# A change to a kernel

A Trainium2 kernel in raw Bass. Each change is traced through the code before it is run; then its result is given, and at the end why.

## The reference

~~~python
import numpy as np
import jax
import jax.numpy as jnp
def _softmax(x, axis=-1):
    return jax.nn.softmax(x, axis=axis)
def _gelu(x):
    return jax.nn.gelu(x, approximate=True)
def _silu(x):
    return jax.nn.silu(x)
def _sigmoid(x):
    return jax.nn.sigmoid(x)
def _layernorm(x, axis=-1, eps=1e-5):
    m = jnp.mean(x, axis=axis, keepdims=True)
    v = jnp.var(x, axis=axis, keepdims=True)
    return (x - m) / jnp.sqrt(v + eps)
def _scatter_add(tgt, idx, src, axis=0):
    return tgt.at[idx].add(src)
def _segment_sum(src, seg, n):
    return jax.ops.segment_sum(src, seg, n)
kernel_name = 'mk_adj_preln_d1_adj_256_011546'
def setup_inputs(seed: int = 0):
    np.random.seed(seed)
    _w = jnp.asarray
    def _rec_inputs():
        import jax
        import jax.numpy as jnp
        _gk = jax.random.key(seed)
        x = -0.0005207 + 1.001 * jax.random.normal(jax.random.fold_in(_gk, 1), (8, 2048, 256), jnp.float32)
        _a = jax.random.bernoulli(jax.random.fold_in(_gk, 2), 0.00195312, (8, 2048, 2048))
        adj = _a.astype(jnp.int32)
        return x, adj
    x, adj = _rec_inputs()
    def _L0_gnn_setup():
        import jax, jax.numpy as jnp
        import numpy as np
        ALPHA = 0.2
        MASK_FILL = -9000000000000000.0
        key = jax.random.key(seed)
        k1, k2, k3, k4 = jax.random.split(key, 4)
        bs, N, fin, fout = (4, 2048, 256, 256)
        h = jax.random.normal(k1, (bs, N, fin), dtype=jnp.float32)
        attn_mask = jax.random.randint(k2, (bs, N, N), 0, 2, dtype=jnp.int32)
        W = jax.random.normal(k3, (fin, fout), dtype=jnp.float32) * 0.0884
        a = jax.random.normal(k4, (2 * fout, 1), dtype=jnp.float32) * 0.105
        return {'h': h, 'attn_mask': attn_mask, 'W': W, 'a': a}
    _L0_gnn_all = _L0_gnn_setup()
    _L0_gnn_in = {k: v for k, v in _L0_gnn_all.items() if k in ('W', 'a', )}
    del _L0_gnn_all
    return {
        "x": x,
        "adj": adj,
        "L0_gnn_W": _L0_gnn_in["W"],
        "L0_gnn_a": _L0_gnn_in["a"],
    }
def reference(x, adj, L0_gnn_W, L0_gnn_a):
    import jax
    import jax.numpy as jnp
    def _L0_gnn_ref(h, attn_mask, W, a):
        import jax, jax.numpy as jnp
        import numpy as np
        ALPHA = 0.2
        MASK_FILL = -9000000000000000.0
        fout = W.shape[1]
        Wh = jnp.einsum('bnf,fo->bno', h, W)
        a1 = a[:fout, 0]
        a2 = a[fout:, 0]
        f1 = Wh @ a1
        f2 = Wh @ a2
        e = f1[:, :, None] + f2[:, None, :]
        e = jnp.where(e >= 0, e, ALPHA * e)
        attention = jnp.where(attn_mask > 0, e, MASK_FILL)
        attention = jax.nn.softmax(attention, axis=1)
        h_prime = jnp.einsum('bij,bjo->bio', attention, Wh)
        return jax.nn.elu(h_prime)
    h = jnp.maximum(_layernorm(x, axis=-1), 0.0)
    x = x + _L0_gnn_ref(h, adj, L0_gnn_W, L0_gnn_a)
    return x
_drawn_inputs = setup_inputs
def setup_inputs(seed=0):
    import zlib
    import numpy as np
    out = dict(_drawn_inputs(seed))
    spreads = {}
    factors = {}
    for name, (base, spread) in spreads.items():
        noise = np.random.default_rng([zlib.crc32(name.encode()), seed]).standard_normal(out[name].shape)
        drawn = base * np.exp(spread * noise) if base else spread * noise
        out[name] = jnp.asarray(drawn.astype(out[name].dtype))
    for name, factor in factors.items():
        out[name] = (out[name] * factor).astype(out[name].dtype)
    return out
~~~

## The kernel

This version passes the check below. Lines that stand in the diff are not repeated here, as marked.

~~~python
from contextlib import ExitStack
from math import log
import concourse.bass as bass
from concourse import mybir
ALU = mybir.AluOpType
ACT = mybir.ActivationFunctionType
AX_X = mybir.AxisListType.X
F32 = mybir.dt.float32
F16 = mybir.dt.float16
BF16 = mybir.dt.bfloat16
I32 = mybir.dt.int32
ABSMAX = bass.bass_isa.ReduceOp.absmax
P = 128
ALPHA = 0.2
EPS = 1e-5
NOT_AN_EDGE = 2.0 ** 56
P_BITS = 14
W_TOP = 16.0
def graph_attention(nc, x, adj, W, a, out):
    B, N, F = x.shape
    FO = W.shape[1]
    C = N // P
    HALF = N // 2
    NB = HALF // P
    G = C // 2
# ... lines 26 to 31 stand in the diff
            return ctx.enter_context(nc.sbuf_tensor(name, shape, dt))
        def psum(name, shape, dt):
            return ctx.enter_context(nc.psum_tensor(name, shape, dt))
        def sem(name):
            return ctx.enter_context(nc.semaphore(name))
        raw = sb("raw", [P, 2, C, P], I32)
        neg = sb("neg", [P, 2, C, P], BF16)
        f1_row = sb("f1_row", [P, N], F32)
        f1_row_leaky = sb("f1_row_leaky", [P, N], F32)
        prob = sb("prob", [P, 2, N], F32)
        direct = sb("direct", [P, 2, 2, HALF], F16)
        stored = sb("stored", [P, 2, G, 2, HALF], F16)
        wh = sb("wh", [P, C, FO], F32)
        v = sb("v", [P, C, 2, FO], F16)
        part = sb("part", [P, NB, FO], F32)
        z_direct = sb("z_direct", [P, NB, FO], F32)
# ... lines 48 to 61 stand in the diff
        w_nat = w_flat.rearrange("p (k o) -> p k o", k=KC)
        a_row = a_flat.rearrange("p (s o) -> p s o", s=2)
        w_cat = prob[:, 1, 0:KC * FW].rearrange("p (k o) -> p k o", k=KC)
        w_hi = sb("w_hi", [P, KC, FW], F16)
        w_lo = sb("w_lo", [P, KC, FW], F16)
        tops = sb("tops", [P, 8], F32)
        stats = sb("stats", [P, 2, 6], F32)
# ... lines 69 to 74 stand in the diff
        total = sb("total", [P, 2], F32)
        inv_total = sb("inv_total", [P, 2], F32)
        acc = psum("acc", [P, NB, FO], F32)
        acc_st = psum("acc_st", [P, 512], F32)
        tp = psum("tp", [P, 2, 512], F32)
        pre = psum("pre", [P, 512], F32)
# ... lines 81 to 93 stand in the diff
        w_max_all = sem("w_max_all")
        w_ready = sem("w_ready")
        neg_ready = sem("neg_ready")
        tp_ready = sem("tp_ready")
        half_ready = sem("half_ready")
        row_scores = sem("row_scores")
        shift_ready = sem("shift_ready")
        prob_ready = sem("prob_ready")
        hi_direct = sem("hi_direct")
        hi_stored = sem("hi_stored")
        lo_direct = sem("lo_direct")
        lo_stored = sem("lo_stored")
        inv_ready = sem("inv_ready")
        v_hi = sem("v_hi")
        v_ready = sem("v_ready")
        direct_done = sem("direct_done")
        stored_done = sem("stored_done")
        part_ready = sem("part_ready")
        z_stored = sem("z_stored")
        z_direct_ready = sem("z_direct_ready")
        z_relu = sem("z_relu")
        z_exp = sem("z_exp")
        elu_ready = sem("elu_ready")
        y_ready = sem("y_ready")
        stats_s = sem("stats_s")
# ... lines 119 to 124 stand in the diff
        ht_ready = sem("ht_ready")
# ... lines 126 to 139 stand in the diff
        LAST = B * C - 1
        def walk(eng, step):
            for j in range(-1, C):
                step(-1, j, -C + j)
            for j in range(C - 1):
                step(0, j, j)
            with eng.Fori(1, B - 1) as b:
                for j in range(-1, C - 1):
                    step(b, j, C + j)
            for j in range(-1, C):
                step(B - 1, j, LAST + 1 - C + j)
            for j in range(C):
                step(B, j, LAST + 1 + j)
        def chunk(s):
            return 0 <= s <= LAST
        def wait(eng, sem, count):
# ... lines 156 to 161 stand in the diff
            r = (NB + i if i < NB else i - NB) * P
            return b - 1, slice(r, r + P)
        def h_prime(i):
            return z_st[:, i % R, :] if i < NB else z_direct[:, i - NB, :]
        block = ctx.enter_context(nc.Block())
        @block.sync
        def _(sp):
            sp.dma_start(w_nat, W.rearrange("(k p) o -> p k o", p=P)).then_inc(w_in, 16)
            sp.dma_start(a_flat,
                         a.rearrange("o one -> one o").to_broadcast([P, 2 * FO])).then_inc(w_in, 16)
            def step(b, j, s):
                t = C * b + j
                if chunk(s + 17):
                    wait(sp, xn_ready, t + 16)
                    c = j + 17
                    sp.dma_start(x_in[:, c % 2, :], x[b + c // C, c % C * P:(c % C + 1) * P, :]
                                 ).then_inc(x_in_s[c % 2], 16)
                if chunk(s + 2):
                    wait(sp, neg_ready, t + 1)
                    c = j + 2
# ... lines 182 to 203 stand in the diff
                t = C * b + j
                def make_wh():
                    pe.wait_ge(ht_ready, t + 16)
                    if s == -15:
                        pe.wait_ge(w_ready, 1)
                    h = h_t[:, (j + 15) % 2]
                    terms = [(h_hilo, w, k) for h_hilo, w in ((0, w_hi), (0, w_lo), (1, w_hi)) for k in range(KC)]
                    for m, (part_h, w, k) in enumerate(terms):
# ... lines 212 to 249 stand in the diff
                    pe.wait_ge(lo_stored, t - 1 - q)
                    if s - 1 > G:
                        if 1 <= ju <= G:
                            pe.wait_ge(z_stored, G * (b + (j - 1) // C - 1) + ju)
                        elif ju == 0:
                            pe.wait_ge(part_ready, G * (b + (j - 1) // C))
                        else:
                            pe.wait_ge(part_ready, G * (b + (j - 1) // C) + ju - G)
                    for c in range(G):
                        p_st = stored[:, group, c]
                        v_c = v[:, group * G + c]
                        rows = slice(q * P, (q + 1) * P)
                        nc.tensor.matmul(acc_st[:, 0:FO], p_st[:, 0, rows], v_c[:, 0, :], start=(c == 0), stop=False)
                        nc.tensor.matmul(acc_st[:, 0:FO], p_st[:, 0, rows], v_c[:, 1, :], start=False, stop=False)
# ... lines 264 to 269 stand in the diff
                    ju = (j - 1) % C
                    pe.wait_ge(lo_direct, t)
                    pe.wait_ge(v_ready, t)
                    if ju == 0:
                        wait(pe, z_direct_ready, b + (j - 1) // C)
                    p_d = direct[:, ju % 2]
                    for m in range(NB):
                        rows = slice(m * P, (m + 1) * P)
                        nc.tensor.matmul(acc[:, m, :], p_d[:, 0, rows], v[:, ju, 0, :],
                                         start=(ju == 0 and m % 2 == 0), stop=False, skip_group_check=True)
                        nc.tensor.matmul(acc[:, m, :], p_d[:, 0, rows], v[:, ju, 1, :],
                                         start=False, stop=False, skip_group_check=True)
                        last = nc.tensor.matmul(acc[:, m, :], p_d[:, 1, rows], v[:, ju, 0, :],
                                                start=False, stop=(ju == C - 1), skip_group_check=True)
                    last.then_inc(direct_done, 1)
                if chunk(s + 16):
                    pe.wait_ge(xn_ready, t + 17)
                    wait(pe, wh_ready, t + 16)
                    if s == -16:
                        pe.wait_ge(ident_f, 1)
                    for k in range(KC):
                        last = nc.tensor.transpose(pre[:, k * P:(k + 1) * P], xn[:, j % 2, k * P:(k + 1) * P], ident[:])
                    last.then_inc(xt_ready, 1)
            walk(pe, step)
        @block.scalar
        def _(act):
            def step(b, j, s):
                t = C * b + j
                if chunk(s + 15):
                    act.wait_ge(xt_ready, t + 16)
# ... lines 300 to 317 stand in the diff
                    wait(act, inv_ready, t - 1)
                    nc.scalar.activation(prob[:, j % 2, :], prob[:, j % 2, :], ACT.Exp, scale=-1.0,
                                         bias=shift[:, j % 2:j % 2 + 1],
                                         accum_out=total[:, j % 2:j % 2 + 1]).then_inc(prob_ready, 1)
                if chunk(s):
                    act.wait_ge(prob_ready, t + 1)
                    wait(act, direct_done, t - 1)
                    nc.scalar.copy(direct[:, j % 2, 0, :], prob[:, j % 2, 0:HALF]).then_inc(hi_direct, 1)
                    if j % G == 0:
                        wait(act, stored_done, t - G)
                    nc.scalar.copy(stored[:, j % C // G, j % G, 0, :], prob[:, j % 2, HALF:N]).then_inc(hi_stored, 1)
                if chunk(s + 15):
                    act.wait_ge(wh_ps, t + 16)
                    act.wait_ge(f_ready, t + 16)
                    wait(act, v_ready, t)
                    nc.scalar.activation(wh[:, (j + 15) % C, :], pre[:, 0:FO], ACT.Copy, scale=2.0 ** P_BITS
                                         ).then_inc(wh_ready, 1)
                if j == 1 and s >= C:
                    act.wait_ge(direct_done, C * b)
                    nc.scalar.activation(z_direct[:].rearrange("p m o -> p (m o)"), acc[:].rearrange("p m o -> p (m o)"),
                                         ACT.Copy, scale=k_out).then_inc(z_direct_ready, 1)
                if chunk(s - 1) and s - 1 >= G and (j - 1) % C >= G:
# ... lines 340 to 348 stand in the diff
            links = [0]
            def link(ins):
                links[0] += 1
                ins.then_inc(set_v, 1)
                dve.wait_ge(set_v, links[0])
            dve.wait_ge(w_in, 32)
            nc.vector.scalar_tensor_tensor(out=w_abs, in0=w_flat, scalar=-1.0, in1=w_flat, op0=ALU.mult,
                                           op1=ALU.max)
            link(nc.vector.scalar_tensor_tensor(out=a_abs, in0=a_flat, scalar=-1.0, in1=a_flat, op0=ALU.mult,
                                                op1=ALU.max))
            nc.vector.reduce_max(tops[:, 0:1], w_abs, AX_X).then_inc(w_max, 1)
            link(nc.vector.reduce_max(tops[:, 1:2], a_abs, AX_X))
            dve.wait_ge(w_max_all, 1)
            link(nc.vector.tensor_scalar(tops[:, 2:3], tops[:, 1:2], 1e-30, None, ALU.max))
            link(nc.vector.tensor_scalar(tops[:, 3:4], tops[:, 7:8], 1e-30, None, ALU.max))
            link(nc.vector.reciprocal(tops[:, 0:2], tops[:, 2:4]))
            link(nc.vector.tensor_scalar(tops[:, 4:5], tops[:, 1:2], W_TOP, None, ALU.mult))
            link(nc.vector.tensor_scalar(tops[:, 5:6], tops[:, 3:4], 2.0 ** -P_BITS / W_TOP, None, ALU.mult))
            link(nc.vector.tensor_scalar(tops[:, 6:7], tops[:, 3:4], tops[:, 2:3], None, ALU.mult))
            link(nc.vector.tensor_scalar(tops[:, 6:7], tops[:, 6:7], -1.0 / W_TOP, None, ALU.mult))
            link(nc.vector.tensor_scalar(a_flat, a_flat, tops[:, 0:1], None, ALU.mult))
            link(nc.vector.tensor_scalar(w_cat[:, :, 0:FO], w_nat, tops[:, 4:5], None, ALU.mult))
            for k in range(KC):
                for side in range(2):
                    link(nc.vector.tensor_tensor(w_abs[:, 0:FO], w_cat[:, k, 0:FO], a_row[:, side, :], ALU.mult))
                    link(nc.vector.reduce_sum(w_cat[:, k, FO + side:FO + side + 1], w_abs[:, 0:FO], AX_X))
            link(nc.vector.tensor_scalar(w_cat[:, :, FO + 1:FW], w_cat[:, :, FO + 1:FW], 1.0 - ALPHA, None, ALU.mult))
            link(nc.vector.tensor_copy(w_hi[:], w_cat))
            nc.vector.tensor_tensor(w_lo[:], w_cat, w_hi[:], ALU.subtract).then_inc(w_ready, 1)
            def step(b, j, s):
                t = C * b + j
                def take_f():
                    dve.wait_ge(wh_ps, t + 16)
                    nc.vector.tensor_scalar(f12[:, (j + 15) % C, :], pre[:, FO:FW], k_f, None, ALU.mult
                                            ).then_inc(f_ready, 1)
                def split_h():
                    dve.wait_ge(ht_hi, t + 16)
# ... lines 386 to 412 stand in the diff
                                                   ).then_inc(row_scores, 1)
                if chunk(s + 15) and j != 0:
                    split_h()
                if chunk(s):
                    dve.wait_ge(row_scores, t + 1)
                    for h in range(2):
                        half = slice(h * HALF, (h + 1) * HALF)
                        dve.wait_ge(tp_ready, 2 * t + h + 1)
                        dve.sem_inc(passed_dve, 1)
# ... lines 422 to 469 stand in the diff
                        dve.wait_ge(part_ready, G * (b - 1) + i + 1)
# ... lines 471 to 494 stand in the diff
            nc.gpsimd.partition_all_reduce(tops[:, 7:8], tops[:, 0:1], P, ABSMAX).then_inc(w_max_all, 1)
            pool.wait_ge(const_ready, 1)
            def step(b, j, s):
                t = C * b + j
                c = j + 17
                if chunk(s + 17):
                    pool.wait_ge(var_s, t + 18)
                    wait(pool, xn_ready, t + 16)
                    nc.gpsimd.tensor_tensor(rstd[:, c % 2:c % 2 + 1], var_eps[:, c % 2:c % 2 + 1], minus_half[:],
                                            ALU.pow).then_inc(rstd_s, 1)
                if chunk(s):
                    pool.wait_ge(hi_direct, t + 1)
                    wait(pool, direct_done, t - 1)
                    nc.gpsimd.tensor_tensor(direct[:, j % 2, 1, :], prob[:, j % 2, 0:HALF], direct[:, j % 2, 0, :],
                                            ALU.subtract).then_inc(lo_direct, 1)
                    st = stored[:, j % C // G, j % G]
                    pool.wait_ge(hi_stored, t + 1)
                    nc.gpsimd.tensor_tensor(st[:, 1, :], prob[:, j % 2, HALF:N], st[:, 0, :], ALU.subtract
# ... lines 513 to 520 stand in the diff
    import numpy as np
    import concourse.bacc as bacc
    from concourse.bass_utils import run_bass_kernel_spmd
    nc = bacc.Bacc("TRN2", target_bir_lowering=False, num_devices=1)
    arrays, args = {}, []
    for name, value in (("x", x), ("adj", adj), ("W", L0_gnn_W), ("a", L0_gnn_a)):
        value = np.ascontiguousarray(value)
        arrays[f"in_{name}"] = value
        args.append(nc.dram_tensor(f"in_{name}", value.shape, mybir.dt.from_np(value.dtype), kind="ExternalInput").ap())
    y = nc.dram_tensor("out", args[0].shape, F32, kind="ExternalOutput").ap()
    graph_attention(nc, *args, y)
    result = run_bass_kernel_spmd(nc, [arrays], core_ids=[0])
    return result.results[0]["out"]
~~~

## The check

Each version is built for the chip and then run in the instruction-level simulator with its race detector on. The run must end, and the outputs must be finite and agree with the reference within bounds. A version can fail by a data race, a semaphore race, a deadlock, NaN or inf, wrong values, a read of memory that it has not written, or a refusal by the build. The simulator fills memory that was never written with NaN and refuses most reads of bytes that still belong to an earlier tile.

## Change 1, to the kernel above

~~~diff
--- before.py
+++ after.py
@@ -26,6 +26,7 @@
     KC = F // P
     FW = FO + 2
     R = 4
+    RY = 8
     assert F == FO == 256 and C == 16 and NB == 8 and G == 8
     with ExitStack() as ctx:
         def sb(name, shape, dt):
@@ -48,14 +49,10 @@
         z_st = sb("z_st", [P, R, FO], F32)
         elu = sb("elu", [P, R, FO], F32)
         x_in = sb("x_in", [P, 2, F], F32)
-        y = sb("y_st", [P, R, FO], F32)
+        y = sb("y", [P, RY, FO], F32)
         xn = sb("xn", [P, 2, F], F32)
         h_t = sb("h_t", [P, 2, 2, KC, P], F16)
         f12 = sb("f12", [P, C, 2], F32)
-        f1_rest = sb("f1_rest", [P, 2, C], F32)
-        f1_cols = sb("f1_cols", [P, 3, C], BF16)
-        f1_parts = sb("f1_parts", [3 * C, P], BF16)
-        pick = sb("pick", [3 * C, C, P], BF16)
         ident = sb("ident", [P, P], F32)
         ident_b = sb("ident_b", [P, P], BF16)
         w_flat, w_abs, a_flat, a_abs = (prob[:, 0, i * 512:(i + 1) * 512] for i in range(4))
@@ -69,6 +66,7 @@
         mv = sb("mv", [P, 2, 2], F32)
         var_eps = sb("var_eps", [P, 2], F32)
         rstd = sb("rstd", [P, 2], F32)
+        offset = sb("offset", [P, 2], F32)
         minus_half = sb("minus_half", [P, 1], F32)
         top = sb("top", [P, 2, 2], F32)
         shift = sb("shift", [P, 2], F32)
@@ -81,13 +79,12 @@
         tp_b = [tp[:, h, :].bitcast(BF16) for h in range(2)]
         raw_in = [sem(f"raw_in{i}") for i in range(2)]
         x_in_s = [sem(f"x_in_s{i}") for i in range(2)]
-        x_res_in = [sem(f"x_res_in{i}") for i in range(R)]
-        y_out = [sem(f"y_out{i}") for i in range(R)]
+        x_res_in = [sem(f"x_res_in{i}") for i in range(RY)]
+        y_out = [sem(f"y_out{i}") for i in range(RY)]
         w_in = sem("w_in")
         ident_0 = sem("ident_0")
         ident_f = sem("ident_f")
         ident_ready = sem("ident_ready")
-        pick_ready = sem("pick_ready")
         const_ready = sem("const_ready")
         set_v = sem("set_v")
         w_max = sem("w_max")
@@ -119,6 +116,7 @@
         mv_s = sem("mv_s")
         var_s = sem("var_s")
         rstd_s = sem("rstd_s")
+        offset_s = sem("offset_s")
         xn_ready = sem("xn_ready")
         xt_ready = sem("xt_ready")
         ht_hi = sem("ht_hi")
@@ -126,14 +124,10 @@
         wh_ps = sem("wh_ps")
         f_ready = sem("f_ready")
         wh_ready = sem("wh_ready")
-        f1_chain = sem("f1_chain")
-        f1_tp = sem("f1_tp")
-        f1_parts_ready = sem("f1_parts_ready")
         f1_piece = sem("f1_piece")
         f1_row_ready = sem("f1_row_ready")
-        f1_scaled = sem("f1_scaled")
+        f1_leaky = sem("f1_leaky")
         passed_dve = sem("passed_dve")
-        passed_pe = sem("passed_pe")
         passed_sp = sem("passed_sp")
         k_out = tops[:, 5:6]
         k_f = tops[:, 6:7]
@@ -156,6 +150,9 @@
             if not isinstance(count, int) or count > 0:
                 eng.wait_ge(sem, count)
         BEGUN = {**{q + 1: [q] for q in range(7)}, 8: [7, 8], 9: [9, 10], 10: [11], 11: [12], 12: [13], 13: [14, 15]}
+        STORES = {j: BEGUN.get(j - 2, []) for j in range(-1, C)}
+        STORES[C - 2] = BEGUN[C - 4] + BEGUN[C - 3]
+        STORES[C - 1] = []
         def begun(j, s):
             return BEGUN.get(j, []) if s >= C else []
         def output_rows(b, i):
@@ -182,22 +179,19 @@
                     sp.dma_start(raw[:, c % 2], adj[b + c // C].rearrange("(c p) j -> p c j", p=P)[
                         :, :, c % C * P:(c % C + 1) * P]).then_inc(raw_in[c % 2], 16)
                 for i in begun(j, s):
-                    if i >= R:
-                        sp.wait_ge(y_out[i % R], 16 * (R * (b - 1) + i // R))
-                        sp.sem_inc(passed_sp, 1)
+                    sp.wait_ge(y_out[i % RY], 16 * (C // RY * (b - 1) + i // RY + 1))
+                    sp.sem_inc(passed_sp, 1)
                     bo, rows = output_rows(b, i)
-                    sp.dma_start(y[:, i % R, :], x[bo, rows, :]).then_inc(x_res_in[i % R], 16)
-                for i in begun(j - 1, s):
+                    sp.dma_start(y[:, i % RY, :], x[bo, rows, :]).then_inc(x_res_in[i % RY], 16)
+                for i in STORES[j] if s >= C else []:
                     sp.wait_ge(y_ready, C * (b - 1) + i + 1)
                     bo, rows = output_rows(b, i)
-                    sp.dma_start(out[bo, rows, :], y[:, i % R, :]).then_inc(y_out[i % R], 16)
-                if s >= C and j == C - 2:
-                    for i in range(R):
-                        sp.wait_ge(y_out[i], 16 * R * b)
-                    sp.sem_inc(passed_sp, 1)
+                    sp.dma_start(out[bo, rows, :], y[:, i % RY, :]).then_inc(y_out[i % RY], 16)
+            for i in range(RY):
+                sp.sem_inc(y_out[i], 16)
             walk(sp, step)
-            for i in range(R):
-                sp.wait_ge(y_out[i], 16 * R * B)
+            for i in range(RY):
+                sp.wait_ge(y_out[i], 16 * (C // RY * B + 1))
         @block.tensor
         def _(pe):
             def step(b, j, s):
@@ -212,38 +206,7 @@
                         last = nc.tensor.matmul(pre[:, 0:FW], h[:, part_h, k, :], w[:, k, :],
                                                 start=(m == 0), stop=(m == len(terms) - 1))
                     last.then_inc(wh_ps, 1)
-                if chunk(s + 15) and j == 0:
-                    make_wh()
-                if j == 0 and chunk(s):
-                    pe.wait_ge(f1_chain, 5 * (b + 1))
-                    wait(pe, half_ready, 2 * t)
-                    if s == 0:
-                        pe.wait_ge(pick_ready, 1)
-                    pe.wait_ge(ident_ready, 1)
-                    pe.sem_inc(passed_pe, 1)
-                    nc.tensor.transpose(tp_b[0][0:3 * C, 0:P], f1_cols[:].rearrange("p s c -> p (s c)"),
-                                        ident_b[:]).then_inc(f1_tp, 1)
-                    pe.wait_ge(f1_parts_ready, b + 1)
-                    for piece in range(4):
-                        if piece >= 2:
-                            pe.wait_ge(f1_scaled, 4 * b + piece - 1)
-                        for m in range(4):
-                            last = nc.tensor.matmul(tp[:, piece % 2, m * P:(m + 1) * P], pick[:, 4 * piece + m, :],
-                                                    f1_parts[:], start=True, stop=True)
-                        last.then_inc(f1_piece, 1)
-                if chunk(s):
-                    pe.wait_ge(neg_ready, t + 1)
-                    if s == 0:
-                        pe.wait_ge(ident_ready, 1)
-                    for h in range(2):
-                        wait(pe, half_ready, 2 * (t - 1) + h + 1)
-                        if j == 0:
-                            pe.wait_ge(f1_scaled, 4 * b + 3 + h)
-                        for m in range(NB):
-                            last = nc.tensor.transpose(tp_b[h][:, m * P:(m + 1) * P], neg[:, j % 2, h * NB + m, :],
-                                                       ident_b[:])
-                        last.then_inc(tp_ready, 1)
-                if G <= s - 1 <= LAST + G:
+                def store_block():
                     ju = (j - 1) % C
                     q = ju % G
                     group = (ju // G + 1) % 2
@@ -264,6 +227,44 @@
                         last = nc.tensor.matmul(acc_st[:, 0:FO], p_st[:, 1, rows], v_c[:, 0, :], start=False,
                                                 stop=(c == G - 1))
                     last.then_inc(stored_done, 1)
+                def spread_f1(piece):
+                    for m in range(4):
+                        last = nc.tensor.matmul(tp[:, piece % 2, m * P:(m + 1) * P],
+                                                f12[:, 4 * piece + m, 0:1].to_broadcast([P, P]), ident[:],
+                                                start=True, stop=True)
+                    last.then_inc(f1_piece, 1)
+                if j == 0 and chunk(s):
+                    pe.wait_ge(f_ready, t + 12)
+                    wait(pe, half_ready, 2 * t)
+                    if s == 0:
+                        pe.wait_ge(ident_f, 1)
+                    spread_f1(0)
+                    spread_f1(1)
+                if chunk(s + 15) and j == 0:
+                    make_wh()
+                if j == 0 and chunk(s):
+                    pe.wait_ge(f1_row_ready, 4 * b + 1)
+                    spread_f1(2)
+                if G <= s - 1 <= LAST + G and j == 0:
+                    store_block()
+                if j == 0 and chunk(s):
+                    pe.wait_ge(f_ready, t + 16)
+                    pe.wait_ge(f1_row_ready, 4 * b + 2)
+                    spread_f1(3)
+                if chunk(s):
+                    pe.wait_ge(neg_ready, t + 1)
+                    if s == 0:
+                        pe.wait_ge(ident_ready, 1)
+                    for h in range(2):
+                        wait(pe, half_ready, 2 * (t - 1) + h + 1)
+                        if j == 0:
+                            pe.wait_ge(f1_row_ready, 4 * b + 3 + h)
+                        for m in range(NB):
+                            last = nc.tensor.transpose(tp_b[h][:, m * P:(m + 1) * P], neg[:, j % 2, h * NB + m, :],
+                                                       ident_b[:])
+                        last.then_inc(tp_ready, 1)
+                if G <= s - 1 <= LAST + G and j != 0:
+                    store_block()
                 if chunk(s + 15) and j != 0:
                     make_wh()
                 if chunk(s - 1):
@@ -300,18 +301,40 @@
                     wait(act, wh_ps, t + 14)
                     nc.scalar.activation(h_t[:, (j + 15) % 2, 0].rearrange("p k c -> p (k c)"), pre[:, 0:F], ACT.Relu
                                          ).then_inc(ht_hi, 1)
+                def copy_f1(piece):
+                    act.wait_ge(f1_piece, 4 * b + piece + 1)
+                    nc.scalar.copy(f1_row[:, piece * 512:(piece + 1) * 512], tp[:, piece % 2, :]
+                                   ).then_inc(f1_row_ready, 1)
+                if j == 0 and chunk(s):
+                    copy_f1(0)
+                    copy_f1(1)
                 for i in begun(j - 1, s):
                     if i >= R:
                         act.wait_ge(y_ready, C * (b - 1) + i - R + 1)
                     if i < NB:
                         act.wait_ge(z_stored, G * (b - 1) + i + 1)
                     nc.scalar.activation(elu[:, i % R, :], h_prime(i), ACT.Relu, scale=-1.0).then_inc(z_relu, 1)
+                for i in begun(j - 1, s):
+                    act.wait_ge(z_relu, C * (b - 1) + i + 1)
+                    nc.scalar.activation(elu[:, i % R, :], elu[:, i % R, :], ACT.Exp, scale=-1.0).then_inc(z_exp, 1)
+                if chunk(s - 1):
+                    ju = (j - 1) % C
+                    act.wait_ge(inv_ready, t)
+                    act.wait_ge(wh_ready, t)
+                    if ju % G == 0:
+                        wait(act, stored_done, t - 1 - G)
+                    nc.scalar.activation(v[:, ju, 0, :], wh[:, ju, :], ACT.Copy, scale=inv_total[:, ju % 2:ju % 2 + 1]
+                                         ).then_inc(v_hi, 1)
                 if j == 0 and chunk(s):
-                    for piece in range(4):
-                        cols = slice(piece * 512, (piece + 1) * 512)
-                        act.wait_ge(f1_piece, 4 * b + piece + 1)
-                        nc.scalar.copy(f1_row[:, cols], tp[:, piece % 2, :]).then_inc(f1_row_ready, 1)
-                        nc.scalar.mul(f1_row_leaky[:, cols], tp[:, piece % 2, :], ALPHA).then_inc(f1_scaled, 1)
+                    copy_f1(2)
+                if chunk(s + 16):
+                    c = j % 2
+                    act.wait_ge(offset_s, t + 17)
+                    wait(act, xt_ready, t + 15)
+                    nc.scalar.activation(xn[:, c, :], x_in[:, c, :], ACT.Identity, scale=rstd[:, c:c + 1],
+                                         bias=offset[:, c:c + 1]).then_inc(xn_ready, 1)
+                if j == 0 and chunk(s):
+                    copy_f1(3)
                 if chunk(s):
                     act.wait_ge(half_ready, 2 * t + 2)
                     act.wait_ge(shift_ready, t + 1)
@@ -340,9 +363,6 @@
                     act.wait_ge(stored_done, t - G)
                     nc.scalar.activation(part[:, (j - 1) % G, :], acc_st[:, 0:FO], ACT.Copy, scale=k_out
                                          ).then_inc(part_ready, 1)
-                for i in begun(j - 1, s):
-                    act.wait_ge(z_relu, C * (b - 1) + i + 1)
-                    nc.scalar.activation(elu[:, i % R, :], elu[:, i % R, :], ACT.Exp, scale=-1.0).then_inc(z_exp, 1)
             walk(act, step)
         @block.vector
         def _(dve):
@@ -386,27 +406,59 @@
                     nc.vector.scalar_tensor_tensor(out=h_t[:, (j + 15) % 2, 1].rearrange("p k c -> p (k c)"), in0=pre[:, 0:F],
                                                    scalar=0.0, in1=h_t[:, (j + 15) % 2, 0].rearrange("p k c -> p (k c)"),
                                                    op0=ALU.max, op1=ALU.subtract).then_inc(ht_ready, 1)
-                if j == 0 and chunk(s + 15):
-                    split_h()
-                if j == 0 and chunk(s):
-                    take_f()
-                    dve.wait_ge(f_ready, t + 16)
-                    f1 = f12[:, :, 0]
-                    nc.vector.tensor_copy(f1_cols[:, 0, :], f1).then_inc(f1_chain, 1)
-                    dve.wait_ge(f1_chain, 5 * b + 1)
-                    nc.vector.tensor_tensor(f1_rest[:, 0, :], f1, f1_cols[:, 0, :], ALU.subtract).then_inc(f1_chain, 1)
-                    dve.wait_ge(f1_chain, 5 * b + 2)
-                    nc.vector.tensor_copy(f1_cols[:, 1, :], f1_rest[:, 0, :]).then_inc(f1_chain, 1)
-                    dve.wait_ge(f1_chain, 5 * b + 3)
-                    nc.vector.tensor_tensor(f1_rest[:, 1, :], f1_rest[:, 0, :], f1_cols[:, 1, :], ALU.subtract
-                                            ).then_inc(f1_chain, 1)
-                    dve.wait_ge(f1_chain, 5 * b + 4)
-                    nc.vector.tensor_copy(f1_cols[:, 2, :], f1_rest[:, 1, :]).then_inc(f1_chain, 1)
-                    dve.wait_ge(f1_tp, b + 1)
-                    nc.vector.tensor_copy(f1_parts[:], tp_b[0][0:3 * C, 0:P]).then_inc(f1_parts_ready, 1)
+                def statistics():
+                    c = (j + 17) % 2
+                    dve.wait_ge(x_in_s[c], 16 * (C // 2 * b + (j + 17) // 2 + 1))
+                    wait(dve, offset_s, t + 16)
+                    nc.vector.bn_stats(stats[:, c, :], x_in[:, c, :]).then_inc(stats_s, 1)
+                def aggregate():
+                    c = (j + 17) % 2
+                    dve.wait_ge(stats_s, t + 18)
+                    dve.sem_inc(passed_dve, 1)
+                    nc.vector.bn_aggr(mv[:, c, :], stats[:, c, :]).then_inc(mv_s, 1)
+                def add_eps():
+                    c = (j + 17) % 2
+                    dve.wait_ge(mv_s, t + 18)
+                    nc.vector.tensor_scalar(var_eps[:, c:c + 1], mv[:, c, 1:2], EPS, None, ALU.add).then_inc(var_s, 1)
+                def make_mask():
+                    j1 = j + 1
+                    dve.wait_ge(raw_in[j1 % 2], 16 * (C // 2 * b + j1 // 2 + 1))
+                    wait(dve, tp_ready, 2 * t)
+                    nc.vector.tensor_scalar(neg[:, j1 % 2], raw[:, j1 % 2], 0.0, NOT_AN_EDGE, ALU.is_le, ALU.mult
+                                            ).then_inc(neg_ready, 1)
+                def split_v():
+                    ju = (j - 1) % C
+                    dve.wait_ge(v_hi, t)
+                    nc.vector.scalar_tensor_tensor(out=v[:, ju, 1, :], in0=wh[:, ju, :],
+                                                   scalar=inv_total[:, ju % 2:ju % 2 + 1],
+                                                   in1=v[:, ju, 0, :], op0=ALU.mult, op1=ALU.subtract
+                                                   ).then_inc(v_ready, 1)
+                if chunk(s - 1):
+                    dve.wait_ge(prob_ready, t)
+                    ju = (j - 1) % 2
+                    wait(dve, v_ready, t - 2)
+                    nc.vector.reciprocal(inv_total[:, ju:ju + 1], total[:, ju:ju + 1]).then_inc(inv_ready, 1)
+                if j == 0:
+                    if chunk(s + 15):
+                        split_h()
+                    if chunk(s + 17):
+                        statistics()
+                    if chunk(s + 15):
+                        take_f()
+                    if chunk(s + 17):
+                        aggregate()
+                    if chunk(s - 1):
+                        split_v()
+                    if chunk(s + 17):
+                        add_eps()
+                    if chunk(s + 1):
+                        make_mask()
+                if chunk(s) and j == 0:
+                    dve.wait_ge(f1_row_ready, 4 * (b + 1))
+                    nc.vector.tensor_scalar(f1_row_leaky[:], f1_row[:], ALPHA, None, ALU.mult).then_inc(f1_leaky, 1)
                 if chunk(s):
                     if j == 0:
-                        dve.wait_ge(f1_scaled, 4 * (b + 1))
+                        dve.wait_ge(f1_leaky, b + 1)
                     wait(dve, lo_stored, t - 1)
                     nc.vector.scalar_tensor_tensor(out=prob[:, j % 2, :], in0=f1_row[:], scalar=f12[:, j % C, 1:2],
                                                    in1=f1_row_leaky[:], op0=ALU.add, op1=ALU.min
@@ -422,48 +474,23 @@
                         nc.vector.tensor_tensor_reduce(
                             out=prob[:, j % 2, half], in0=tp_b[h], in1=prob[:, j % 2, half], scale=1.0, scalar=3.0e38,
                             op0=ALU.add, op1=ALU.min, accum_out=top[:, j % 2, h:h + 1]).then_inc(half_ready, 1)
+                if j != 0:
+                    if chunk(s + 15):
+                        take_f()
+                    if chunk(s - 1):
+                        split_v()
+                if chunk(s):
                     dve.wait_ge(half_ready, 2 * t + 2)
                     nc.vector.tensor_scalar(shift[:, j % 2:j % 2 + 1], top[:, j % 2, 0:1], top[:, j % 2, 1:2],
                                             P_BITS * log(2.0), ALU.min, ALU.add).then_inc(shift_ready, 1)
-                if chunk(s - 1):
-                    dve.wait_ge(prob_ready, t)
-                    ju = (j - 1) % C
-                    nc.vector.reciprocal(inv_total[:, ju % 2:ju % 2 + 1], total[:, ju % 2:ju % 2 + 1]
-                                         ).then_inc(inv_ready, 1)
-                    dve.wait_ge(inv_ready, t)
-                    dve.wait_ge(wh_ready, t)
-                    if ju % G == 0:
-                        wait(dve, stored_done, t - 1 - G)
-                    inv = inv_total[:, ju % 2:ju % 2 + 1]
-                    nc.vector.tensor_scalar(v[:, ju, 0, :], wh[:, ju, :], inv, None, ALU.mult).then_inc(v_hi, 1)
-                    dve.wait_ge(v_hi, t)
-                    nc.vector.scalar_tensor_tensor(out=v[:, ju, 1, :], in0=wh[:, ju, :], scalar=inv,
-                                                   in1=v[:, ju, 0, :], op0=ALU.mult, op1=ALU.subtract
-                                                   ).then_inc(v_ready, 1)
-                if chunk(s + 15) and j != 0:
-                    take_f()
-                c = j + 17
-                if chunk(s + 17):
-                    dve.wait_ge(x_in_s[c % 2], 16 * (C // 2 * b + c // 2 + 1))
-                    wait(dve, rstd_s, t + 16)
-                    nc.vector.bn_stats(stats[:, c % 2, :], x_in[:, c % 2, :]).then_inc(stats_s, 1)
-                    dve.wait_ge(stats_s, t + 18)
-                    dve.sem_inc(passed_dve, 1)
-                    nc.vector.bn_aggr(mv[:, c % 2, :], stats[:, c % 2, :]).then_inc(mv_s, 1)
-                    dve.wait_ge(mv_s, t + 18)
-                    nc.vector.tensor_scalar(var_eps[:, c % 2:c % 2 + 1], mv[:, c % 2, 1:2], EPS, None, ALU.add
-                                            ).then_inc(var_s, 1)
-                if chunk(s + 1):
-                    j1 = j + 1
-                    dve.wait_ge(raw_in[j1 % 2], 16 * (C // 2 * b + j1 // 2 + 1))
-                    wait(dve, tp_ready, 2 * t)
-                    nc.vector.tensor_scalar(neg[:, j1 % 2], raw[:, j1 % 2], 0.0, NOT_AN_EDGE, ALU.is_le, ALU.mult
-                                            ).then_inc(neg_ready, 1)
-                if chunk(s + 17):
-                    dve.wait_ge(rstd_s, t + 18)
-                    wait(dve, xt_ready, t + 16)
-                    nc.vector.tensor_scalar(xn[:, c % 2, :], x_in[:, c % 2, :], mv[:, c % 2, 0:1],
-                                            rstd[:, c % 2:c % 2 + 1], ALU.subtract, ALU.mult).then_inc(xn_ready, 1)
+                if chunk(s + 17) and j != 0:
+                    statistics()
+                for i in begun(j - 1, s):
+                    dve.wait_ge(z_exp, C * (b - 1) + i + 1)
+                    nc.vector.scalar_tensor_tensor(out=elu[:, i % R, :], in0=elu[:, i % R, :], scalar=-1.0,
+                                                   in1=h_prime(i), op0=ALU.add, op1=ALU.max).then_inc(elu_ready, 1)
+                if chunk(s + 17) and j != 0:
+                    aggregate()
                 for i in begun(j, s):
                     if i < NB:
                         dve.wait_ge(stored_done, t - G)
@@ -471,24 +498,24 @@
                         nc.vector.scalar_tensor_tensor(out=z_st[:, i % R, :], in0=acc_st[:, 0:FO], scalar=k_out,
                                                        in1=part[:, i, :], op0=ALU.mult, op1=ALU.add
                                                        ).then_inc(z_stored, 1)
-                for i in begun(j - 1, s):
-                    dve.wait_ge(z_exp, C * (b - 1) + i + 1)
-                    nc.vector.scalar_tensor_tensor(out=elu[:, i % R, :], in0=elu[:, i % R, :], scalar=-1.0,
-                                                   in1=h_prime(i), op0=ALU.add, op1=ALU.max).then_inc(elu_ready, 1)
+                if chunk(s + 17) and j != 0:
+                    add_eps()
+                if chunk(s + 1) and j != 0:
+                    make_mask()
+                if chunk(s + 17):
+                    c = (j + 17) % 2
+                    dve.wait_ge(rstd_s, t + 18)
+                    wait(dve, xn_ready, t + 16)
+                    nc.vector.tensor_scalar(offset[:, c:c + 1], mv[:, c, 0:1], rstd[:, c:c + 1], -1.0, ALU.mult,
+                                            ALU.mult).then_inc(offset_s, 1)
             walk(dve, step)
         @block.gpsimd
         def _(pool):
             nc.gpsimd.memset(ident[:], 0.0).then_inc(ident_0, 1)
-            nc.gpsimd.memset(pick[:], 0.0).then_inc(ident_0, 1)
             nc.gpsimd.memset(minus_half[:], -0.5).then_inc(const_ready, 1)
-            pool.wait_ge(ident_0, 2)
+            pool.wait_ge(ident_0, 1)
             nc.gpsimd.affine_select(out=ident[:], in_=ident[:], compare_op=ALU.not_equal, fill=1.0, base=0,
                                     pattern=[[-1, P]], channel_multiplier=1).then_inc(ident_f, 1)
-            for third in range(3):
-                pool.wait_ge(ident_0, 2 + third)
-                last = nc.gpsimd.affine_select(out=pick[:], in_=pick[:], compare_op=ALU.not_equal, fill=1.0,
-                                               base=-C * third, pattern=[[-1, C], [0, P]], channel_multiplier=1)
-                last.then_inc(ident_0 if third < 2 else pick_ready, 1)
             pool.wait_ge(ident_f, 1)
             nc.gpsimd.tensor_copy(ident_b[:], ident[:]).then_inc(ident_ready, 1)
             pool.wait_ge(w_max, 1)
@@ -513,8 +540,8 @@
                                             ).then_inc(lo_stored, 1)
                 for i in begun(j - 1, s):
                     pool.wait_ge(elu_ready, C * (b - 1) + i + 1)
-                    pool.wait_ge(x_res_in[i % R], 16 * (R * (b - 1) + i // R + 1))
-                    nc.gpsimd.tensor_tensor(y[:, i % R, :], y[:, i % R, :], elu[:, i % R, :], ALU.add
+                    pool.wait_ge(x_res_in[i % RY], 16 * (C // RY * (b - 1) + i // RY + 1))
+                    nc.gpsimd.tensor_tensor(y[:, i % RY, :], y[:, i % RY, :], elu[:, i % R, :], ALU.add
                                             ).then_inc(y_ready, 1)
             walk(pool, step)
 def kernel(x, adj, L0_gnn_W, L0_gnn_a):
~~~

### Trace

**Step 1. Hunks in order.**
- `RY = 8`; `y` becomes `[P, RY, FO]`. The `f1_rest`, `f1_cols`, `f1_parts` and `pick` buffers go; `offset [P,2]` is new.
- `x_res_in` and `y_out` grow to eight semaphores each. `pick_ready`, `f1_chain`, `f1_tp`, `f1_parts_ready`, `f1_scaled` and `passed_pe` go; `offset_s` and `f1_leaky` come.
- `STORES` sets the step of each output store. SP primes `y_out` by 16 and waits per slot.
- PE: `store_block` becomes a function. `spread_f1` writes `tp` straight from `f12`. The j=0 order is new.
- ACT: `copy_f1`, the Exp of `elu` earlier, `v[...,0,:]` moved here from DVE, `xn` moved here from DVE.
- DVE: helpers reordered; `f1_row_leaky` made from `f1_row`; `offset` added.
- Pool: `pick` code removed, `ident_0` wait 1, `y` indexed by RY.

**Step 2. Space and names.** `y` grows by 4096 bytes per partition and `offset` takes 8. `pick` frees 16·128·2 = 4096, and `f1_parts`, `f1_rest`, `f1_cols` free 256+128+96. The total falls. No printed line still waits on a removed semaphore. With one memset left on `ident_0`, `pool.wait_ge(ident_0, 1)` matches.

**Step 3. Stores and loads of y.** `STORES[3]=[0]` up to `STORES[13]=[12]`, and `STORES[14]=BEGUN[12]+BEGUN[13]=[13,14,15]`. All sixteen appear once, ascending, which suits the counting `y_ready`. Key -1 exists for the first step after the Fori, and `STORES[15]=[]`.

Can a load overwrite a row not yet stored? At b=1, i=0 waits `y_out[0]` for 16, which is the priming. i=8, at j=8, waits for 32, the store of i=0 issued at j=3. At b=2, i=0 waits for 48, the store of i=8 from j=10. The latest pair is i=15 at j=13 after i=7, stored at j=10. The final wait 16·(2B+1) counts priming plus 2B stores.

**Step 4. Is the primed semaphore ambiguous?** The Trainium skill's DMA page says a DMA's semaphore must be 0 at first DMA use, so 16 there deserves attention. The stated mechanism is counting to the full 16. Here each slot has one store in flight: a next store needs `y_ready`, which needs `x_res_in`, whose load waited for the previous store. The priming precedes them all, since the first load waits for it. The count stays unambiguous; whether the builder objects to a nonzero start is not visible, and remains a small risk.

**Step 5. spread_f1 values and operands.** `f12[:, c, 0:1].to_broadcast([P, P])` is stationary and `ident` moving, both F32 in SBUF. The product is out[i,j] = sum over p of f1[p]·I[p,j] = f1[j], on every partition, as the row needs. Four 128-column outputs fill one 2 KiB bank; each has `start=True` and nothing accumulates later, so clearing the bits is harmless.

Are the inputs there? After step t `f_ready` is t+16. Pieces 0 to 2 use chunks 0..11, and `pe.wait_ge(f_ready, t + 12)` covers them. Piece 3 waits for t+16.

Bank reuse: piece 2 waits `f1_row_ready` 4b+1, piece 3 waits 4b+2, the transposes wait 4b+3 and 4b+4. Pieces 0 and 1 wait `half_ready` 2t, the last DVE reads of both banks. No overlap is left.

**Step 6. Row buffers on DVE.** ACT overwrites `f1_row` only after `f1_piece`, behind `half_ready` 2t, hence after the last row-score read. DVE waits `f1_row_ready` 4(b+1), writes `f1_row_leaky`, then waits `f1_leaky` b+1 before the min. ALPHA·f1_row equals the old second ACT copy. The removed DVE wait on `f_ready` also ordered its own reads of `f12`; the last `f1_row_ready` comes from ACT's copy of piece 3, which PE spreads after `f_ready` t+16, so that order survives. The overwrite of `f12` slot 0 at j=1 follows all four pieces by the same wait.

**Step 7. Does j=0 deadlock?** PE runs spreads 0 and 1, `make_wh`, spread 2, store, spread 3, transposes. ACT does the h relu, copies 0 and 1, v_hi, copy 2, xn, copy 3. DVE does inv, split_h, statistics, take_f, aggregate, split_v, add_eps, mask, leaky.
- `make_wh` needs split_h, which needs the h relu: free.
- take_f needs `make_wh`, before spread 2: free.
- split_v needs v_hi, ahead of copy 2: free; v_hi needs inv and the previous `wh`.
- spread 3 needs take_f; the store at j=0 needs `part_ready` G(b-1)+7, already given at step 15.
- `neg_ready` t+1 comes from the previous step.
Every edge points backward, so the step ends.

**Step 8. Other steps, say j=9.** DVE's take_f now precedes split_v. take_f needs PE's `make_wh`, ahead of PE's `v_ready` wait. v_hi needs `stored_done` t-1-G: at t=16b+9 that is 16b, the store at step 8. split_v precedes `shift`, and ACT issues v_hi before its Exp that waits on `shift_ready`. DVE's `elu` op waits for `z_exp`, which ACT also gives before `shift_ready`. ACT's relu for i=8 waits on `y_ready` of i=4, done by Pool at step 6. Pool waits `var_s` now behind `z_stored`; PE's store needs only earlier `lo_stored` counts. No cycle.

**Step 9. v on two engines.** At ju=0, v_hi waits `stored_done` 16b-8, the last read of group 0 at j=0. DVE's low part waits `v_hi`, inheriting that order and those on `inv_total` and `wh`. `wh` slot (j+15)%16 = ju is rewritten only after `v_ready` t. `inv_total[ju%2]` is rewritten after `v_ready` t-2, which follows both reads.

**Step 10. Normalisation.** offset = mean·rstd·(-1) and xn = x·rstd + offset, as before. DVE's offset count after step t is t+18, so ACT's wait for t+17 is the previous step's chunk j+16, slot j%2. `xn` reuse waits `xt_ready` t+15, the transposes two steps back. SP, Pool and DVE wait `xn_ready` t+16 before reusing `x_in`, `rstd`, `offset`: chunk t+15, same parity. At t=-15 statistics wait for `offset_s` 1, given at t=-17. Per-partition scale and bias are allowed by the Trainium skill's ScalarE page.

**Step 11. elu slots across batches.** ACT waits `y_ready` only for i≥4. For i=0 at j=2, `direct_done` 16b at step 1 implies `lo_direct` 16b, issued on Pool after the y adds of step 14; Pool's cores each work through their own partitions in order. At b=B, `act.wait_ge(direct_done, C * b)` supplies the same order. Exp moving earlier keeps its `z_relu` wait.

**Step 12. Tail.** At b=B, j=0, s=128: `chunk(s-1)` still runs inv, v_hi, split_v, and the store runs at its j=0 place; later steps skip the chunk work on all engines alike.

**Step 13. Weighing.** No fault was reached. The riskiest new access is the reuse of the `tp` banks by spreads and transposes, closed by `pe.wait_ge(f1_row_ready, 4 * b + 3 + h)` and its companions. Residual doubt lies with the primed DMA semaphore and the broadcast stationary operand. The forecast is a pass.

Verdict before the run: it passes the check (chance of passing: 80 in 100).

### Result

The version passed the check.

## Why change 1 passed

A near version deadlocked:

~~~text
DeadlockException: Deadlock detected!
simulate(): machine quiescent with 5 timeline(s) still parked — deadlock:
  Core 0: SP waits for an instruction of its own.
  The program has branches, so an instruction said to be still to come may never run.
  Core 0: SP is stuck at I-450 (EventSemaphore, just before kernel.py:181): y_out2 (Sem110) is 32 and must be >= 48. SP I-335 (DMACopy, kernel.py:185) adds 16 on each pass of its loop, and SP is stuck in that loop at I-450; 13 more instructions would add to it.
[cut]
~~~

From that version to this one (the hunks that bear on the fault; one other is left out):

~~~diff
--- before.py
+++ after.py
@@ -27,4 +27,5 @@
     FW = FO + 2
     R = 4
+    RY = 8
     assert F == FO == 256 and C == 16 and NB == 8 and G == 8
     with ExitStack() as ctx:
@@ -49,5 +50,5 @@
         elu = sb("elu", [P, R, FO], F32)
         x_in = sb("x_in", [P, 2, F], F32)
-        y = sb("y_st", [P, R, FO], F32)
+        y = sb("y", [P, RY, FO], F32)
         xn = sb("xn", [P, 2, F], F32)
         h_t = sb("h_t", [P, 2, 2, KC, P], F16)
@@ -79,6 +80,6 @@
         raw_in = [sem(f"raw_in{i}") for i in range(2)]
         x_in_s = [sem(f"x_in_s{i}") for i in range(2)]
-        x_res_in = [sem(f"x_res_in{i}") for i in range(R)]
-        y_out = [sem(f"y_out{i}") for i in range(R)]
+        x_res_in = [sem(f"x_res_in{i}") for i in range(RY)]
+        y_out = [sem(f"y_out{i}") for i in range(RY)]
         w_in = sem("w_in")
         ident_0 = sem("ident_0")
@@ -150,4 +151,7 @@
                 eng.wait_ge(sem, count)
         BEGUN = {**{q + 1: [q] for q in range(7)}, 8: [7, 8], 9: [9, 10], 10: [11], 11: [12], 12: [13], 13: [14, 15]}
+        STORES = {j: BEGUN.get(j - 2, []) for j in range(-1, C)}
+        STORES[C - 2] = BEGUN[C - 4] + BEGUN[C - 3]
+        STORES[C - 1] = []
         def begun(j, s):
             return BEGUN.get(j, []) if s >= C else []
@@ -176,17 +180,17 @@
                         :, :, c % C * P:(c % C + 1) * P]).then_inc(raw_in[c % 2], 16)
                 for i in begun(j, s):
-                    sp.wait_ge(y_out[i % R], 16 * (R * (b - 1) + i // R + 1))
+                    sp.wait_ge(y_out[i % RY], 16 * (C // RY * (b - 1) + i // RY + 1))
                     sp.sem_inc(passed_sp, 1)
                     bo, rows = output_rows(b, i)
-                    sp.dma_start(y[:, i % R, :], x[bo, rows, :]).then_inc(x_res_in[i % R], 16)
-                for i in begun(j - 2, s) + (begun(j - 1, s) if j == C - 2 else []):
+                    sp.dma_start(y[:, i % RY, :], x[bo, rows, :]).then_inc(x_res_in[i % RY], 16)
+                for i in STORES[j] if s >= C else []:
                     sp.wait_ge(y_ready, C * (b - 1) + i + 1)
                     bo, rows = output_rows(b, i)
-                    sp.dma_start(out[bo, rows, :], y[:, i % R, :]).then_inc(y_out[i % R], 16)
-            for i in range(R):
+                    sp.dma_start(out[bo, rows, :], y[:, i % RY, :]).then_inc(y_out[i % RY], 16)
+            for i in range(RY):
                 sp.sem_inc(y_out[i], 16)
             walk(sp, step)
-            for i in range(R):
-                sp.wait_ge(y_out[i], 16 * (R * B + 1))
+            for i in range(RY):
+                sp.wait_ge(y_out[i], 16 * (C // RY * B + 1))
         @block.tensor
         def _(pe):
~~~

The fragile place is SP's own order within one step: it issues the loads of `begun(j, s)` first and the stores afterwards, so a load may wait only for a store from an earlier step. The message pins this: `y_out2` is 32 and must be at least 48.

In the near version that wait is `16 * (R * (b - 1) + i // R + 1)`, which gives 48 at b=1, i=10, loaded at j=9. The 32 are the priming and the store of row 2. The third 16 comes from the store of row 6, begun at j=7 and stored by `begun(j - 2, s)` at j=9, behind the wait on the same engine.

With `RY = 8`, row 10 waits for `16 * (C // RY * (b - 1) + i // RY + 1)` = 32: priming plus row 2, stored at j=5. The closest pair is row 15 at j=13 against row 7, stored at j=10. The rule comes from the code: SP issues in order.

The near version would also store rows 14 and 15 a second time at j=15, since `begun(13, s)` returns them again; `STORES[C - 1] = []` prevents that. No run shows it: the near version stopped earlier.

On a chip. No chip run of this version is shown, and a pass in the simulator leaves that open.

The trace in hindsight. Step 3 decided it. Its numbers recount: load 8 at j=8 needs 32, row 0 is stored at j=3, row 15 follows row 7 by three steps, and the last wait counts the priming plus 2B stores per slot.

Step 8 is false where it says "needs only earlier `lo_stored` counts": for `s - 1 > G` the store also waits on `z_stored` or `part_ready`. At j=9 that is `z_stored` 8b, given at j=8, so the conclusion stands.

Step 13 named the `tp` banks as riskiest; the near version broke at the `y` ring.

The pass settles, for this builder and simulator, the two doubts left open: the primed `y_out` and the broadcast stationary operand.

To carry over. When stores are delayed behind loads on one in-order queue, list for each load the step that issues the store it waits for, and check that it is an earlier step with the ring depth used. Check too that a special last step does not issue a store twice.
